# Pacing of the embedding gathers on the GpSimd queue with a filler instruction and its scratch buffer

A Trainium2 kernel in raw Bass, reviewed for correctness before it was run.

## The reference

~~~python
import numpy as np
import jax
import jax.numpy as jnp
def _softmax(x, axis=-1):
    return jax.nn.softmax(x, axis=axis)
def _gelu(x):
    return jax.nn.gelu(x, approximate=True)
def _silu(x):
    return jax.nn.silu(x)
def _sigmoid(x):
    return jax.nn.sigmoid(x)
def _layernorm(x, axis=-1, eps=1e-05):
    m = jnp.mean(x, axis=axis, keepdims=True)
    v = jnp.var(x, axis=axis, keepdims=True)
    return (x - m) / jnp.sqrt(v + eps)
def _scatter_add(tgt, idx, src, axis=0):
    return tgt.at[idx].add(src)
def _segment_sum(src, seg, n):
    return jax.ops.segment_sum(src, seg, n)
kernel_name = 'mk_dlrm_tower_d1_rec_r8_7e560a'
def setup_inputs(seed: int=0):
    np.random.seed(seed)
    _w = jnp.asarray
    def _rec_inputs():
        import jax
        import jax.numpy as jnp
        _tk = jax.random.key(seed)
        dense_ctx = jax.random.normal(jax.random.fold_in(_tk, 190), (512, 16), jnp.float32)
        ids = jnp.stack([jax.random.randint(jax.random.fold_in(_tk, 200 + f), (512,), 0, v, jnp.int32) for f, v in enumerate([1250, 12500, 125000, 12500, 1000, 1250, 1000, 1000, 1250, 12500, 12500, 1250, 12500, 125000, 1000, 125000, 1000, 12500, 1000, 12500, 1000, 12500, 1250, 1250, 1000, 1250, 1000, 1250, 1000, 1250, 1000, 1000])], axis=1)
        tbl_0 = 0.05 * jax.random.normal(jax.random.fold_in(_tk, 500 + 0), (1250, 64), jnp.float32)
        tbl_1 = 0.05 * jax.random.normal(jax.random.fold_in(_tk, 500 + 1), (12500, 64), jnp.float32)
        tbl_2 = 0.05 * jax.random.normal(jax.random.fold_in(_tk, 500 + 2), (125000, 64), jnp.float32)
        tbl_3 = 0.05 * jax.random.normal(jax.random.fold_in(_tk, 500 + 3), (12500, 64), jnp.float32)
        tbl_4 = 0.05 * jax.random.normal(jax.random.fold_in(_tk, 500 + 4), (1000, 64), jnp.float32)
        tbl_5 = 0.05 * jax.random.normal(jax.random.fold_in(_tk, 500 + 5), (1250, 64), jnp.float32)
        tbl_6 = 0.05 * jax.random.normal(jax.random.fold_in(_tk, 500 + 6), (1000, 64), jnp.float32)
        tbl_7 = 0.05 * jax.random.normal(jax.random.fold_in(_tk, 500 + 7), (1000, 64), jnp.float32)
        tbl_8 = 0.05 * jax.random.normal(jax.random.fold_in(_tk, 500 + 8), (1250, 64), jnp.float32)
        tbl_9 = 0.05 * jax.random.normal(jax.random.fold_in(_tk, 500 + 9), (12500, 64), jnp.float32)
        tbl_10 = 0.05 * jax.random.normal(jax.random.fold_in(_tk, 500 + 10), (12500, 64), jnp.float32)
        tbl_11 = 0.05 * jax.random.normal(jax.random.fold_in(_tk, 500 + 11), (1250, 64), jnp.float32)
        tbl_12 = 0.05 * jax.random.normal(jax.random.fold_in(_tk, 500 + 12), (12500, 64), jnp.float32)
        tbl_13 = 0.05 * jax.random.normal(jax.random.fold_in(_tk, 500 + 13), (125000, 64), jnp.float32)
        tbl_14 = 0.05 * jax.random.normal(jax.random.fold_in(_tk, 500 + 14), (1000, 64), jnp.float32)
        tbl_15 = 0.05 * jax.random.normal(jax.random.fold_in(_tk, 500 + 15), (125000, 64), jnp.float32)
        tbl_16 = 0.05 * jax.random.normal(jax.random.fold_in(_tk, 500 + 16), (1000, 64), jnp.float32)
        tbl_17 = 0.05 * jax.random.normal(jax.random.fold_in(_tk, 500 + 17), (12500, 64), jnp.float32)
        tbl_18 = 0.05 * jax.random.normal(jax.random.fold_in(_tk, 500 + 18), (1000, 64), jnp.float32)
        tbl_19 = 0.05 * jax.random.normal(jax.random.fold_in(_tk, 500 + 19), (12500, 64), jnp.float32)
        tbl_20 = 0.05 * jax.random.normal(jax.random.fold_in(_tk, 500 + 20), (1000, 64), jnp.float32)
        tbl_21 = 0.05 * jax.random.normal(jax.random.fold_in(_tk, 500 + 21), (12500, 64), jnp.float32)
        tbl_22 = 0.05 * jax.random.normal(jax.random.fold_in(_tk, 500 + 22), (1250, 64), jnp.float32)
        tbl_23 = 0.05 * jax.random.normal(jax.random.fold_in(_tk, 500 + 23), (1250, 64), jnp.float32)
        tbl_24 = 0.05 * jax.random.normal(jax.random.fold_in(_tk, 500 + 24), (1000, 64), jnp.float32)
        tbl_25 = 0.05 * jax.random.normal(jax.random.fold_in(_tk, 500 + 25), (1250, 64), jnp.float32)
        tbl_26 = 0.05 * jax.random.normal(jax.random.fold_in(_tk, 500 + 26), (1000, 64), jnp.float32)
        tbl_27 = 0.05 * jax.random.normal(jax.random.fold_in(_tk, 500 + 27), (1250, 64), jnp.float32)
        tbl_28 = 0.05 * jax.random.normal(jax.random.fold_in(_tk, 500 + 28), (1000, 64), jnp.float32)
        tbl_29 = 0.05 * jax.random.normal(jax.random.fold_in(_tk, 500 + 29), (1250, 64), jnp.float32)
        tbl_30 = 0.05 * jax.random.normal(jax.random.fold_in(_tk, 500 + 30), (1000, 64), jnp.float32)
        tbl_31 = 0.05 * jax.random.normal(jax.random.fold_in(_tk, 500 + 31), (1000, 64), jnp.float32)
        _rk = jax.random.fold_in(_tk, 7)
        W_top1 = 0.0441942 * jax.random.normal(jax.random.fold_in(_tk, 801), (512, 512), jnp.float32)
        W_top2 = 0.0441942 * jax.random.normal(jax.random.fold_in(_tk, 802), (512, 256), jnp.float32)
        W_top3 = 0.0625 * jax.random.normal(jax.random.fold_in(_tk, 803), (256, 1), jnp.float32)
        b_top1 = jnp.zeros((512,), jnp.float32)
        b_top2 = jnp.zeros((256,), jnp.float32)
        return (dense_ctx, ids, tbl_0, tbl_1, tbl_2, tbl_3, tbl_4, tbl_5, tbl_6, tbl_7, tbl_8, tbl_9, tbl_10, tbl_11, tbl_12, tbl_13, tbl_14, tbl_15, tbl_16, tbl_17, tbl_18, tbl_19, tbl_20, tbl_21, tbl_22, tbl_23, tbl_24, tbl_25, tbl_26, tbl_27, tbl_28, tbl_29, tbl_30, tbl_31, W_top1, b_top1, W_top2, b_top2, W_top3)
    dense_ctx, ids, tbl_0, tbl_1, tbl_2, tbl_3, tbl_4, tbl_5, tbl_6, tbl_7, tbl_8, tbl_9, tbl_10, tbl_11, tbl_12, tbl_13, tbl_14, tbl_15, tbl_16, tbl_17, tbl_18, tbl_19, tbl_20, tbl_21, tbl_22, tbl_23, tbl_24, tbl_25, tbl_26, tbl_27, tbl_28, tbl_29, tbl_30, tbl_31, W_top1, b_top1, W_top2, b_top2, W_top3 = _rec_inputs()
    def _L0_rec_setup():
        import jax, jax.numpy as jnp
        import numpy as np
        key = jax.random.key(seed)
        k1, k2 = jax.random.split(key)
        B, F, D = (512, 32, 64)
        P = F * (F - 1) // 2
        x = jax.random.normal(k1, (B, F, D), dtype=jnp.float32)
        W = jax.random.normal(k2, (P, D, D), dtype=jnp.float32) * (1.0 / np.sqrt(D))
        return {'x': x, 'W': W}
    _L0_rec_all = _L0_rec_setup()
    _L0_rec_in = {k: v for k, v in _L0_rec_all.items() if k in ('W',)}
    del _L0_rec_all
    return {'dense_ctx': dense_ctx, 'ids': ids, 'tbl_0': tbl_0, 'tbl_1': tbl_1, 'tbl_2': tbl_2, 'tbl_3': tbl_3, 'tbl_4': tbl_4, 'tbl_5': tbl_5, 'tbl_6': tbl_6, 'tbl_7': tbl_7, 'tbl_8': tbl_8, 'tbl_9': tbl_9, 'tbl_10': tbl_10, 'tbl_11': tbl_11, 'tbl_12': tbl_12, 'tbl_13': tbl_13, 'tbl_14': tbl_14, 'tbl_15': tbl_15, 'tbl_16': tbl_16, 'tbl_17': tbl_17, 'tbl_18': tbl_18, 'tbl_19': tbl_19, 'tbl_20': tbl_20, 'tbl_21': tbl_21, 'tbl_22': tbl_22, 'tbl_23': tbl_23, 'tbl_24': tbl_24, 'tbl_25': tbl_25, 'tbl_26': tbl_26, 'tbl_27': tbl_27, 'tbl_28': tbl_28, 'tbl_29': tbl_29, 'tbl_30': tbl_30, 'tbl_31': tbl_31, 'W_top1': W_top1, 'b_top1': b_top1, 'W_top2': W_top2, 'b_top2': b_top2, 'W_top3': W_top3, 'L0_rec_W': _L0_rec_in['W']}
def reference(dense_ctx, ids, tbl_0, tbl_1, tbl_2, tbl_3, tbl_4, tbl_5, tbl_6, tbl_7, tbl_8, tbl_9, tbl_10, tbl_11, tbl_12, tbl_13, tbl_14, tbl_15, tbl_16, tbl_17, tbl_18, tbl_19, tbl_20, tbl_21, tbl_22, tbl_23, tbl_24, tbl_25, tbl_26, tbl_27, tbl_28, tbl_29, tbl_30, tbl_31, W_top1, b_top1, W_top2, b_top2, W_top3, L0_rec_W):
    import jax
    import jax.numpy as jnp
    def _L0_rec_ref(x, W):
        import jax, jax.numpy as jnp
        import numpy as np
        F = x.shape[1]
        idx_i, idx_j = np.triu_indices(F, k=1)
        xi = x[:, idx_i, :]
        xj = x[:, idx_j, :]
        left = jnp.einsum('bpd,pde->bpe', xi, W)
        out = jnp.sum(left * xj, axis=-1)
        return out
    e = jnp.stack([tbl_0[ids[:, 0]], tbl_1[ids[:, 1]], tbl_2[ids[:, 2]], tbl_3[ids[:, 3]], tbl_4[ids[:, 4]], tbl_5[ids[:, 5]], tbl_6[ids[:, 6]], tbl_7[ids[:, 7]], tbl_8[ids[:, 8]], tbl_9[ids[:, 9]], tbl_10[ids[:, 10]], tbl_11[ids[:, 11]], tbl_12[ids[:, 12]], tbl_13[ids[:, 13]], tbl_14[ids[:, 14]], tbl_15[ids[:, 15]], tbl_16[ids[:, 16]], tbl_17[ids[:, 17]], tbl_18[ids[:, 18]], tbl_19[ids[:, 19]], tbl_20[ids[:, 20]], tbl_21[ids[:, 21]], tbl_22[ids[:, 22]], tbl_23[ids[:, 23]], tbl_24[ids[:, 24]], tbl_25[ids[:, 25]], tbl_26[ids[:, 26]], tbl_27[ids[:, 27]], tbl_28[ids[:, 28]], tbl_29[ids[:, 29]], tbl_30[ids[:, 30]], tbl_31[ids[:, 31]]], axis=1)
    z = _L0_rec_ref(e, L0_rec_W)
    z = z.reshape(z.shape[0], -1)
    h = jnp.concatenate([z, dense_ctx], axis=1)
    h = jnp.maximum(h @ W_top1 + b_top1, 0.0)
    h = jnp.maximum(h @ W_top2 + b_top2, 0.0)
    y = h @ W_top3
    return y
_drawn_inputs = setup_inputs
def setup_inputs(seed=0):
    import zlib
    import numpy as np
    out = dict(_drawn_inputs(seed))
    spreads = {'b_top1': (0.0, 0.1), 'b_top2': (0.0, 0.1)}
    factors = {}
    for name, (base, spread) in spreads.items():
        noise = np.random.default_rng([zlib.crc32(name.encode()), seed]).standard_normal(out[name].shape)
        drawn = base * np.exp(spread * noise) if base else spread * noise
        out[name] = jnp.asarray(drawn.astype(out[name].dtype))
    for name, factor in factors.items():
        out[name] = (out[name] * factor).astype(out[name].dtype)
    return out
~~~

## The kernel before

This version passed the check below.

~~~python
from contextlib import ExitStack
import numpy as np
import concourse.bass as bass
from concourse import mybir
ALU = mybir.AluOpType
ACT = mybir.ActivationFunctionType
AXIS = mybir.AxisListType
F32 = mybir.dt.float32
I32 = mybir.dt.int32
U32 = mybir.dt.uint32
B, F, D = 512, 32, 64
P = 128
H1, H2 = 512, 256
BT = B // P
NP = F // 2
BANK = 512
GU = 4
PARTS = BT
PB = P
HOT_FIELDS = [4, 6, 7, 14, 16, 18, 20, 24]
FIELDS = [f for f in range(F) if f not in HOT_FIELDS] + HOT_FIELDS
HOT_FROM = NP - len(HOT_FIELDS) // 2
HOT_ROWS, HOT_PER = 1024, 8
HOT_P = HOT_ROWS // HOT_PER
def units(n, *ms):
    return [(n, m) for m in ms]
def strided(n, m):
    return [(n + k, m + k) for k in range(0, NP, 4)]
GROUPS = [
    [(n, None) for n in (1, 3, 5, 7)],
    [(n, None) for n in (9, 11, 13, 15)],
    units(14, 0, 1, 2, 3),
    units(15, 0, 1, 2, 3),
    units(4, 0, 1, 2, 3),
    units(5, 0, 1, 2, 3),
    strided(1, 0),
    units(6, 0, 1, 2, 3),
    strided(2, 0),
    units(7, 0, 1, 2, 3),
    units(14, 4, 5, 6, 7),
    units(15, 4, 5, 6, 7),
    units(8, 0, 1, 2, 3),
    units(8, 4, 5, 6, 7),
    units(9, 0, 1, 2, 3),
    units(9, 4, 5, 6, 7),
    units(10, 0, 1, 2, 3),
    strided(2, 1),
    units(10, 4, 5, 6, 7),
    strided(3, 0),
    units(11, 0, 1, 2, 3),
    units(11, 4, 5, 6, 7),
    units(14, 8, 9, 10, 11),
    units(15, 8, 9, 10, 11),
    units(12, 0, 1, 2, 3),
    units(12, 4, 5, 6, 7),
    units(12, 8, 9, 10, 11),
    units(13, 0, 1, 2, 3),
    units(13, 4, 5, 6, 7),
    units(13, 8, 9, 10, 11),
    strided(3, 1),
    strided(3, 2),
]
NG = len(GROUPS)
ORDER = [
    "h12 h13 h14 h15 t8-10 t11 29C 26C 1C 23A r2 22C r1 2A r1 3A t0-3 27C 20C 24C 14A r1 t6-7 r1 12A 16C r1 7A 18A "
    "31C t4-5 r1 11A 17C 21A 4C 10A r2 30C 15C 19C 0C r2 25C 8C 13A 6C 9C r3 +t8-15 28A 5A",
    "1C 22C r2 23A 26C 29C r1 10A 18A 21A 28A r1 f0 t3-7 z0 15C 25C 13A r2 11A 16D r3 t0-2 2A 9C 5A 27C r1 6C 24C "
    "20C 17C r2 12A 4C 19C s1.16 30C r4 7A 14A 3A 31C r3 +t8-15 0C 8C",
    "29C 26C r2 23A 1C 22C r1 18A 28A 21A 13A f1 z1 25D 10A 11A r2 s2.25 a0.1 a0.3 t0-7 16D 24C 30C 12A r2 2A 14A "
    "19C 15C s2.16 r1 a0.0 27C 17C 8C 31C 7A r3 +t13-15 4C 20C 5A 0C 3A r4 +t8-12 +23A 6C 9C",
    "26D 1C r3 21A 13A 18A 11A r2 28A 22D 29P 10A s3.22 a0.2 15P 12A t0-7 f2 s3.26 z2 b0 20P 27P 19C 8C 30C r2 2A "
    "9P 7A 17C r2 24P 31C 14A 6C r2 0C 4P 25D 5A r2 c0 16D 3A",
    "a1.0 e3 s3.25 a1.3 y3 a1.2 s3.16 a1.1 d2 f3 z3 b1 a2.0 a2.1 a2.2 a2.3 c1 b2 c2",
]
def steps():
    out = []
    for part, line in enumerate(ORDER):
        for word in line.split():
            at = part + word.count("+")
            kind, rest = word.lstrip("+")[0], word.lstrip("+")[1:]
            if kind == "h":
                out.append(("hot", at, int(rest)))
            elif kind == "t":
                ends = [int(n) for n in rest.split("-")]
                out.append(("turn", at, ends[0], ends[-1] - ends[0] + 1))
            elif kind == "r":
                out.append(("reduce", int(rest)))
            elif kind == "s":
                out.append(("sum",) + tuple(int(n) for n in rest.split(".")))
            elif kind == "f":
                out.append(("fold", int(rest)))
            elif kind == "z":
                out.append(("z", int(rest)))
            elif kind in "eyd":
                out.append(({"e": "early fold", "y": "early z", "d": "early l1"}[kind], int(rest)))
            elif kind == "a":
                out.append(("l1",) + tuple(int(k) for k in rest.split(".")))
            elif kind in "bc":
                out.append((f"l{2 + (kind == 'c')}", int(rest)))
            else:
                out.append(("main", at, int(word[:-1]), word[-1]))
    return out
STEPS = steps()
WAY = {step[1:3]: step[3] for step in STEPS if step[0] == "main"}
SEQ = [step[:3] if step[0] == "main" else step for step in STEPS
       if step[0] in ("hot", "turn", "main", "l1", "l2", "l3")]
SLOT = {item: i for i, item in enumerate(SEQ)}
LEFT_BUFS = 3
LAST = PARTS - 1
LAST_SPAN = 2
def places():
    place, before = {}, {}
    free = list(range(LEFT_BUFS))
    had = [None] * LEFT_BUFS
    for step in STEPS:
        item = step[:3] if step[0] == "main" else step
        if step[0] == "early l1":
            place[step] = free.pop(0)
            before[step] = had[place[step]]
        elif step[:2] == ("l1", LAST_SPAN):
            place[item], before[item] = place["early l1", LAST_SPAN], None
        elif item in SLOT:
            s = free.pop(0)
            free.append(s)
            place[item], before[item] = s, had[s]
            had[s] = item
    return place, before
SLOT_OF, BEFORE = places()
TURN_OF = {(item[1], item[2] + i): item for item in SEQ if item[0] == "turn" for i in range(item[3])}
TURN_OF.update({item[1:]: item for item in SEQ if item[0] == "hot"})
MAINS = [item[1:] for item in SEQ if item[0] == "main"]
GOES = {way: [at for at in MAINS if WAY[at] == way] for way in "CADP"}
DVE_SUMS = [step[1:] for step in STEPS if step[0] == "sum"]
COLS_TO = [sum(p <= part for p, _ in GOES["C"]) for part in range(PARTS)]
NACT = len(GOES["A"]) // PARTS
ACT_GROUPS = [g for part, g in GOES["A"] if part == 0]
W_ORDER = [g for part, g in MAINS if part == 0]
GATHERS = [
    [8, 9, 10, 11, 0, 1, 2, 3, 6, 7, 4, 5],
    [8, 9, 10, 11, 12, 13, 14, 15, 4, 5, 6, 7, 3, 0, 1, 2],
    [8, 9, 10, 11, 12, 13, 14, 15, 4, 5, 6, 7, 0, 1, 2, 3],
    [13, 14, 15, 8, 9, 10, 11, 12, 4, 5, 6, 7, 0, 1, 2, 3],
]
ROW_BUFS = 2
AT_ONCE = 8
PACE = 1.0
def fetches():
    out = {}
    todo = [(part, n, h) for part in range(PARTS) for n in GATHERS[part] for h in range(2)][2 * AT_ONCE:]
    last = 0
    for k, (part, n, h) in enumerate(todo):
        free = max(MAINS.index((part - ROW_BUFS, g)) for g in range(NG)) if part >= ROW_BUFS else 0
        last = max(last, free, int(PACE * k))
        out.setdefault(MAINS[last], []).append((part, n, h))
    return out
INSIDE = [g for g in range(NG) if any(m is None for _, m in GROUPS[g])]
LATEST = [g for part, g in reversed(MAINS) if part == LAST and g not in ACT_GROUPS + INSIDE][:16 - NACT]
FIRST = ACT_GROUPS + LATEST
SECOND = [g for g in range(NG) if g not in FIRST]
PLACE = {g: (c, q) for c, gs in enumerate([FIRST, SECOND]) for q, g in enumerate(gs)}
NZ = 4
def z_place(g, half, i, o):
    c, q = PLACE[g]
    return 32 * (2 * (i % 2) + half) + 2 * q + o, 2 * c + i // 2
FOLDED = [[k for k in range(NZ) if any(WAY[part, g] != "C" and PLACE[g][0] == k // 2 for g in range(NG))]
          for part in range(PARTS)]
EARLY = STEPS.index(("early fold", LAST))
assert all(step[0] != "main" or step[2] in FIRST for step in STEPS[EARLY:]) and 2 in FOLDED[LAST]
assert all(step[0] != "main" or step[1] < LAST or step[3] != "C" or step[2] in SECOND for step in STEPS[:EARLY])
STARTS = {next(at for at in GOES["C"] if at[0] == part): part for part in range(PARTS)}
LATE_COLS = [step[1:3] for step in STEPS[EARLY:] if step[0] == "main" and step[3] == "C"]
if LATE_COLS:
    STARTS[LATE_COLS[0]] = LAST + 1
COL_BUFS = 8
ACT_BUFS = 6
DVE_BUFS = 2
POOL_BUFS = 2
SPANS = [slice(0, 2 * PB), slice(2 * PB, 3 * PB), slice(3 * PB, 4 * PB)]
def moving_of(unit, half):
    n, m = unit
    if m is None:
        return n - 1 + half
    return n
def moved(n, m):
    return [n - 1, n] if m is None else [n]
def pair_index(i, j):
    return i * F - i * (i + 1) // 2 + (j - i - 1)
def step_of(group):
    units = [n if m is None else m for n, m in group]
    return units[1] - units[0]
def build(nc, a):
    ctx = ExitStack()
    with ctx:
        def sb(name, shape, dt=F32):
            return ctx.enter_context(nc.sbuf_tensor(name, shape, dt))
        def sem(name):
            return ctx.enter_context(nc.semaphore(name))
        ident = sb("ident", [P, P])
        selector = sb("selector", [P, 62])
        ids = sb("ids", [P, BT, F], I32)
        rows = sb("rows", [P, ROW_BUFS, NP, 2, D])
        xt = sb("xt", [P, 2, NP, PB])
        w = sb("w", [P, NG, GU, P])
        prod_col = sb("prod_col", [P, COL_BUFS, 2, GU, PB])
        prod_act = sb("prod_act", [P, ACT_BUFS, 16, D])
        prod_dve = sb("prod_dve", [P, DVE_BUFS, 16, D])
        dense = sb("dense", [P, 2, B])
        sums = sb("sums", [P, 2, NZ * P])
        prod_pool = sb("prod_pool", [P, POOL_BUFS, 16, D])
        z = sb("z", [P, NZ, B])
        w1 = sb("w1", [P, NZ, H1])
        w2 = sb("w2", [P, H1 // P, H2])
        w3 = sb("w3", [P, H2 // P])
        b1 = sb("b1", [P, H1 // P])
        b2 = sb("b2", [P, H2 // P])
        h1 = sb("h1", [P, H1 // P, 2 * PB])
        h2 = sb("h2", [P, H2 // P, 2 * PB])
        y = sb("y", [P, B // 4])
        row_no = sb("row_no", [HOT_P, HOT_PER], I32)
        row_cast = sb("row_cast", [HOT_P, HOT_PER])
        hot_ids = sb("hot_ids", [P, len(HOT_FIELDS)], I32)
        hot_cast = sb("hot_cast", [P, len(HOT_FIELDS)])
        hot = prod_col[:HOT_P].rearrange("p c h u b -> p (c h u b)").rearrange("p (f k b) -> p f k b", k=HOT_PER, b=PB)
        hot_tables = [t[:HOT_P, i, :].rearrange("p (k d) -> p k d", d=D) for t in (z, w1) for i in range(NZ)]
        left = ctx.enter_context(nc.psum_tensor("left", [P, LEFT_BUFS, 2 * BANK], F32))
        zsum = ctx.enter_context(nc.psum_tensor("zsum", [P, BANK], F32))
        spread_more = ctx.enter_context(nc.psum_tensor("spread_more", [P, BANK], F32))
        ids_loaded = sem("ids_loaded")
        hot_ids_loaded = sem("hot_ids_loaded")
        tables_loaded = [sem(f"tables_loaded{n}") for n in range(HOT_FROM, NP)]
        row_no_ready = sem("row_no_ready")
        hot_casts = sem("hot_casts")
        ids_spread = sem("ids_spread")
        hot_made = sem("hot_made")
        rows_loaded = [[sem(f"rows_loaded{s}_{n}") for n in range(NP)] for s in range(ROW_BUFS)]
        w_loaded = [sem(f"w_loaded{c}") for c in range(NG)]
        dense_zero = sem("dense_zero")
        dense_loaded = sem("dense_loaded")
        mlp_loaded = sem("mlp_loaded")
        ident_zero = sem("ident_zero")
        ident_ready = sem("ident_ready")
        selector_zero = sem("selector_zero")
        selector_ready = sem("selector_ready")
        left_done = sem("left_done")
        left_taken = sem("left_taken")
        reduce_done = sem("reduce_done")
        act_added = sem("act_added")
        dve_summed = sem("dve_summed")
        pool_halved = sem("pool_halved")
        pool_summed = sem("pool_summed")
        sums_zero = sem("sums_zero")
        folded = sem("folded")
        z_done = sem("z_done")
        y_stored = sem("y_stored")
        def quarter(span):
            return slice(span.start // 4, span.stop // 4)
        def cols(part):
            return slice(PB * part, PB * part + PB)
        def slot(item):
            return left[:, SLOT_OF[item], :]
        def spread(i):
            return (zsum, spread_more)[i // 4][:HOT_P, PB * (i % 4):PB * (i % 4) + PB]
        def zsums(pair):
            return zsum[:, 2 * PB * pair:2 * PB * pair + 2 * PB]
        def block_at(k):
            return BANK * (k // 2) + PB * (k % 2)
        def sums_of(part, g):
            c, q = PLACE[g]
            a = sums[:, part % 2, 2 * P * c:2 * P * c + 2 * P]
            return a.rearrange("p (u h r) -> p h u r", u=GU, h=2)[:, :, :, 2 * q:2 * q + 2]
        def gathers(part, n):
            return sum(p % ROW_BUFS == part % ROW_BUFS for p in range(part + 1)) - (
                n >= HOT_FROM and part % ROW_BUFS == 0)
        def count(order, part):
            return sum(p <= part for p, _ in order)
        def summed(part, g):
            way = WAY[part, g]
            if way == "A":
                return act_added, GOES["A"].index((part, g)) + 1
            if way == "P":
                return pool_summed, GOES["P"].index((part, g)) + 1
            return dve_summed, DVE_SUMS.index((part, g)) + 1
        block = ctx.enter_context(nc.Block())
        @block.sync
        def _(sp):
            sp.dma_start(hot_ids[:], a["hot_ids"]).then_inc(hot_ids_loaded, 16)
            sp.dma_start(ids[:], a["ids"].rearrange("(t p) f -> p t f", p=P)).then_inc(ids_loaded, 16)
            for i, f in enumerate(HOT_FIELDS):
                sp.dma_start(hot_tables[i], a[f"tbl_{f}"].rearrange("(p k) d -> p k d", k=HOT_PER)
                             ).then_inc(tables_loaded[i // 2], 16)
            for k, g in enumerate(W_ORDER):
                if k >= 10:
                    sp.wait_ge(rows_loaded[0][GATHERS[0][min((k - 10) // 2 + 1, AT_ONCE - 1)]], 32)
                sp.dma_start(w[:, g, :, :], a["pair_w"][g]).then_inc(w_loaded[g], 16)
            sp.wait_ge(dense_zero, 1)
            for r, u in a["dense_rows"]:
                k = a["dense_rows"].index((r, u))
                sp.dma_start(dense[r:r + 1, u, :], a["dense_t"][k:k + 1, :]).then_inc(dense_loaded, 16)
            sp.wait_ge(left_taken, max(SLOT[item] for item in SEQ if item[0] == "hot") + 1)
            for dst, name in ((w1, "w_top1"), (w2, "w_top2"), (w3, "w_top3"), (b1, "b_top1"), (b2, "b_top2")):
                sp.dma_start(dst[:], a[name]).then_inc(mlp_loaded, 16)
            for i, span in enumerate(SPANS):
                sp.wait_ge(left_taken, SLOT["l3", i] + 1)
                sp.dma_start(a["out"][span, :].rearrange("(q b) o -> q (b o)", q=4), y[::32, quarter(span)]).then_inc(y_stored, 16)
            sp.wait_ge(y_stored, 16 * len(SPANS))
        @block.gpsimd
        def _(pool):
            pool.memset(ident[:], 0.0).then_inc(ident_zero, 1)
            pool.wait_ge(ident_zero, 1)
            pool.affine_select(out=ident[:], in_=ident[:], compare_op=ALU.not_equal, fill=1.0, base=0,
                               pattern=[[-1, P]], channel_multiplier=1).then_inc(ident_ready, 1)
            pool.iota(row_no[:], pattern=[[1, HOT_PER]], base=0, channel_multiplier=HOT_PER).then_inc(row_no_ready, 1)
            pool.wait_ge(ids_loaded, 16)
            def fetch(part, n, h):
                f = FIELDS[2 * n + h]
                pool.indirect_dma_start(
                    out=rows[:, part % ROW_BUFS, n, h, :], out_offset=None,
                    in_=a[f"tbl_{f}"],
                    in_offset=bass.IndirectOffsetOnAxis(ap=ids[:, part, f:f + 1].bitcast(U32), axis=0),
                ).then_inc(rows_loaded[part % ROW_BUFS][n], 16)
            def add_halves(part, g):
                i = GOES["P"].index((part, g))
                prod = prod_pool[:, i % POOL_BUFS, :, :]
                width = D // 2
                halved = 5 * i
                while width > 1:
                    pool.tensor_tensor(prod[:, :, :width], prod[:, :, :width], prod[:, :, width:2 * width], ALU.add
                                       ).then_inc(pool_halved, 1)
                    halved += 1
                    pool.wait_ge(pool_halved, halved)
                    width //= 2
                if part >= 2:
                    pool.wait_ge(folded, part - 1)
                last = prod.rearrange("p (h u o) d -> p h u o d", h=2, o=2)
                pool.tensor_tensor(sums_of(part, g), last[:, :, :, :, 0], last[:, :, :, :, 1], ALU.add
                                   ).then_inc(pool_summed, 1)
            for n in GATHERS[0][:AT_ONCE]:
                for h in range(2):
                    fetch(0, n, h)
            pool.wait_ge(sums_zero, 1)
            after = fetches()
            for part, g in MAINS:
                if WAY[part, g] == "P" or (part, g) in after:
                    pool.wait_ge(left_taken, SLOT["main", part, g] + 1)
                if WAY[part, g] == "P":
                    add_halves(part, g)
                for at in after.get((part, g), []):
                    fetch(*at)
        @block.scalar
        def _(act):
            act.wait_ge(sums_zero, 1)
            act.wait_ge(hot_made, len(HOT_FIELDS))
            for part in range(PARTS):
                if part >= 2:
                    act.wait_ge(folded, part - 1)
                for j, g in enumerate(g for p, g in GOES["A"] if p == part):
                    act.wait_ge(left_taken, SLOT["main", part, g] + 1)
                    for e in range(16):
                        half, i, o = e // 8, e // 2 % 4, e % 2
                        k = 64 * i + 32 * half + 2 * PLACE[g][1] + o
                        p = prod_act[:, (NACT * part + j) % ACT_BUFS, e, :]
                        op = act.activation(p, p, ACT.Copy, accum_out=sums[:, part % 2, k:k + 1])
                    op.then_inc(act_added, 1)
        @block.vector
        def _(dve):
            dve.memset(selector[:], 0.0).then_inc(selector_zero, 1)
            dve.wait_ge(selector_zero, 1)
            dve.memset(selector[0:D, 30:31], 1.0)
            dve.memset(selector[D:P, 31:32], 1.0).then_inc(selector_ready, 1)
            dve.memset(dense[:], 0.0).then_inc(dense_zero, 1)
            dve.memset(sums[:], 0.0).then_inc(sums_zero, 1)
            dve.wait_ge(row_no_ready, 1)
            dve.tensor_copy(row_cast[:], row_no[:]).then_inc(hot_casts, 1)
            dve.wait_ge(hot_ids_loaded, 16)
            dve.tensor_copy(hot_cast[:], hot_ids[:]).then_inc(hot_casts, 1)
            for i in range(len(HOT_FIELDS)):
                if i == 0:
                    dve.wait_ge(hot_casts, 2)
                if i % 4 == 0:
                    dve.wait_ge(ids_spread, min(i + 4, len(HOT_FIELDS)))
                dve.tensor_tensor(hot[:, i, :, :], spread(i).unsqueeze(1).to_broadcast([HOT_P, HOT_PER, PB]),
                                  row_cast[:].unsqueeze(2).to_broadcast([HOT_P, HOT_PER, PB]), ALU.is_equal
                                  ).then_inc(hot_made, 1)
            def take_hot(item):
                _, part, n = item
                dve.tensor_copy(xt[:, part, n, :], slot(item)[:, :PB]).then_inc(left_taken, 1)
            def take_turned(item):
                _, part, n, count = item
                halves = slot(item).rearrange("p (h c) -> p h c", h=2)[:, :, :D * count]
                dve.tensor_copy(xt[:, part % 2, n:n + count, :].rearrange("p n (h b) -> p h n b", h=2),
                                halves.rearrange("p h (n b) -> p h n b", b=D)).then_inc(left_taken, 1)
            def take_row_group(item):
                _, part, g = item
                n, m = GROUPS[g][0]
                way = WAY[part, g]
                ring, bufs, order = {"A": (prod_act, ACT_BUFS, GOES["A"]), "D": (prod_dve, DVE_BUFS, GOES["D"]),
                                     "P": (prod_pool, POOL_BUFS, GOES["P"])}[way]
                i = order.index((part, g))
                if i >= bufs:
                    dve.wait_ge(*summed(*order[i - bufs]))
                out = ring[:, i % bufs, :, :]
                for k in range(m, m + GU):
                    if SLOT[TURN_OF[part, k]] > SLOT[item]:
                        dve.wait_ge(rows_loaded[part % ROW_BUFS][k], 32 * gathers(part, k))
                other = rows[:, part % ROW_BUFS, m:m + GU, :, :].rearrange("p m h d -> p (m h d)")
                dve.tensor_tensor(out.rearrange("p (h j) d -> p h (j d)", h=2),
                                  slot(item).rearrange("p (h j) -> p h j", h=2),
                                  other.unsqueeze(1).to_broadcast([P, 2, BANK]), ALU.mult).then_inc(left_taken, 1)
            def take_col_group(item):
                _, part, g = item
                c = GOES["C"].index((part, g))
                if c >= COL_BUFS:
                    dve.wait_ge(reduce_done, c - COL_BUFS + 1)
                turned = max(SLOT[TURN_OF[part, k]] for n, m in GROUPS[g] for k in moved(n, m))
                others = max([SLOT[TURN_OF[part, m]] for n, m in GROUPS[g] if m is not None], default=turned)
                if others > turned:
                    dve.wait_ge(left_taken, others + 1)
                out = prod_col[:, c % COL_BUFS, :, :, :]
                inp = slot(item).rearrange("p (h u b) -> p h u b", h=2, b=PB)
                n, m = GROUPS[g][0]
                if m is None:
                    other = xt[:, part % 2, n - 1:n - 1 + 2 * GU, :].rearrange("p (u h) b -> p h u b", h=2)
                else:
                    step = step_of(GROUPS[g])
                    other = xt[:, part % 2, m:m + (GU - 1) * step + 1:step, :].unsqueeze(1).to_broadcast([P, 2, GU, PB])
                op = dve.tensor_tensor(out, inp, other, ALU.mult)
                op.then_inc(left_taken, 1)
            def take_l1(item):
                _, i, k = item
                n = SPANS[i].stop - SPANS[i].start
                at = block_at(k) if i == LAST_SPAN else 0
                dve.tensor_scalar(h1[:, k, :n], slot(item)[:, at:at + n], b1[:, k:k + 1], 0.0, ALU.add, ALU.max
                                  ).then_inc(left_taken, 1)
            def take_l2(item):
                _, i = item
                n = SPANS[i].stop - SPANS[i].start
                for k in range(H2 // P):
                    op = dve.tensor_scalar(h2[:, k, :n], slot(item)[:, BANK * k:BANK * k + n], b2[:, k:k + 1], 0.0,
                                           ALU.add, ALU.max)
                op.then_inc(left_taken, 1)
            def take_l3(item):
                _, i = item
                n = SPANS[i].stop - SPANS[i].start
                dve.tensor_copy(y[:, quarter(SPANS[i])], slot(item)[:, :n // 4]).then_inc(left_taken, 1)
            def sum_rows(part, g):
                if DVE_SUMS[0] == (part, g):
                    dve.wait_ge(sums_zero, 1)
                if part >= 2:
                    dve.wait_ge(folded, part - 1)
                dve.wait_ge(left_taken, SLOT["main", part, g] + 1)
                prod = prod_dve[:, GOES["D"].index((part, g)) % DVE_BUFS, :, :]
                dve.tensor_reduce(sums_of(part, g), prod.rearrange("p (h u o) d -> p h u o d", h=2, o=2), AXIS.X, ALU.add
                                  ).then_inc(dve_summed, 1)
            def take_z(part):
                if part == 0:
                    dve.wait_ge(dense_loaded, 16 * NP)
                dve.wait_ge(folded, part + 1 + (part == LAST))
                op = dve.tensor_copy(z[:, :2, cols(part)], zsums(0).rearrange("p (c b) -> p c b", b=PB))
                if part < LAST:
                    op = take_z_inside(part)
                op.then_inc(z_done, 1)
            def take_z_inside(part):
                return dve.tensor_tensor(z[:, 2:, cols(part)], zsums(1).rearrange("p (c b) -> p c b", b=PB),
                                         dense[:, :, cols(part)], ALU.add)
            for step in STEPS:
                kind = step[0]
                if kind in ("reduce", "fold", "early fold", "early l1"):
                    continue
                if kind == "early z":
                    dve.wait_ge(folded, LAST + 1)
                    take_z_inside(LAST).then_inc(z_done, 1)
                    continue
                if kind == "sum":
                    sum_rows(*step[1:])
                    continue
                if kind == "z":
                    take_z(step[1])
                    continue
                item = step[:3] if kind == "main" else step
                if item == ("l1", 0, 0):
                    dve.wait_ge(mlp_loaded, 80)
                both = item[:2] == ("l1", LAST_SPAN) and item[2] % 2 == 0
                dve.wait_ge(left_done, SLOT[item] + 1 + both)
                if kind == "hot":
                    take_hot(item)
                elif kind == "turn":
                    take_turned(item)
                elif kind == "l1":
                    take_l1(item)
                elif kind == "l2":
                    take_l2(item)
                elif kind == "l3":
                    take_l3(item)
                elif step[3] == "C":
                    take_col_group(item)
                else:
                    take_row_group(item)
        @block.tensor
        def _(pe):
            def spread_ids():
                pe.wait_ge(ident_ready, 1)
                pe.wait_ge(hot_casts, 2)
                for i in range(len(HOT_FIELDS)):
                    pe.matmul(spread(i), hot_cast[:, i:i + 1].to_broadcast([P, HOT_P]), ident[:], start=True, stop=True
                              ).then_inc(ids_spread, 1)
            def look_up(item):
                _, part, n = item
                i = 2 * (n - HOT_FROM)
                pe.wait_ge(tables_loaded[n - HOT_FROM], 32)
                pe.wait_ge(hot_made, i + 2)
                for k in range(HOT_PER):
                    for h in range(2):
                        mm = pe.matmul(slot(item)[D * h:D * h + D, :PB], hot_tables[i + h][:, k, :], hot[:, i + h, k, :],
                                       start=(k == 0), stop=(k == HOT_PER - 1), tile_position=(0, D * h))
                mm.then_inc(left_done, 1)
            def turn(item):
                _, part, n, count = item
                for i in range(count):
                    pe.wait_ge(rows_loaded[part % ROW_BUFS][n + i], 32 * gathers(part, n + i))
                    for half in range(2):
                        own = slice(D * half, D * half + D)
                        mm = pe.transpose(slot(item)[:, BANK * half + D * i:BANK * half + D * i + D],
                                          rows[own, part % ROW_BUFS, n + i, :, :].rearrange("p h d -> p (h d)"),
                                          ident[own, own])
                mm.then_inc(left_done, 1)
            def row_group(item):
                _, part, g = item
                n = GROUPS[g][0][0]
                for half in range(2):
                    own = slice(D * half, D * half + D)
                    mm = pe.matmul(slot(item)[:, BANK * half:BANK * half + BANK], xt[own, part % 2, n, :],
                                   w[own, g, :, :], start=True, stop=True)
                mm.then_inc(left_done, 1)
            def col_group(item):
                _, part, g = item
                for i, unit in enumerate(GROUPS[g]):
                    for half in range(2):
                        own = slice(D * half, D * half + D)
                        col = BANK * half + PB * i
                        mm = pe.matmul(slot(item)[:, col:col + PB], w[own, g, i, :],
                                       xt[own, part % 2, moving_of(unit, half), :], start=True, stop=True)
                mm.then_inc(left_done, 1)
            def reduce(c):
                part, g = GOES["C"][c]
                pair, q = PLACE[g]
                pe.wait_ge(left_taken, SLOT["main", part, g] + 1)
                first = (part, g) in STARTS
                if STARTS.get((part, g)):
                    pe.wait_ge(z_done, STARTS[part, g])
                for half in range(2):
                    for odd in range(2):
                        s = 2 * odd + half
                        mm = pe.matmul(zsums(pair)[32 * s:32 * s + 32, :],
                                       selector[:, 30 - 2 * q:62 - 2 * q],
                                       prod_col[:, c % COL_BUFS, half, odd::2, :],
                                       start=first, stop=False, tile_position=(0, 32 * s))
                mm.then_inc(reduce_done, 1)
            def fold(part):
                pe.wait_ge(act_added, NACT * (part + 1))
                if count(DVE_SUMS, part):
                    pe.wait_ge(dve_summed, count(DVE_SUMS, part))
                if count(GOES["P"], part):
                    pe.wait_ge(pool_summed, count(GOES["P"], part))
                if part == LAST:
                    pe.wait_ge(z_done, LAST + 1)
                fold_chunks(part, [k for k in FOLDED[part] if part < LAST or k < 2], part == LAST and not LATE_COLS)
            def early_fold():
                pe.wait_ge(dve_summed, sum(step[0] == "sum" for step in STEPS[:EARLY]))
                pooled = sum(step[0] == "main" and step[3] == "P" for step in STEPS[:EARLY])
                if pooled:
                    pe.wait_ge(pool_summed, pooled)
                fold_chunks(LAST, [k for k in FOLDED[LAST] if k >= 2], False)
            def fold_chunks(part, chunks, start):
                for k in chunks:
                    mm = pe.matmul(zsums(k // 2)[:, PB * (k % 2):PB * (k % 2) + PB],
                                   sums[:, part % 2, P * k:P * k + P], ident[:],
                                   start=start and k == 0, stop=(k == chunks[-1]))
                mm.then_inc(folded, 1)
            def early_layer1():
                pe.wait_ge(mlp_loaded, 80)
                pe.wait_ge(z_done, LAST + 1)
                for k in range(H1 // P):
                    for c in (2, 3):
                        pe.matmul(slot(("early l1", LAST_SPAN))[:, block_at(k):block_at(k) + PB], w1[:, c, P * k:P * k + P],
                                  z[:, c, SPANS[LAST_SPAN]], start=(k % 2 == 0 and c == 2),
                                  stop=False)
            def layer1(item):
                _, i, k = item
                n = SPANS[i].stop - SPANS[i].start
                if i == LAST_SPAN:
                    pe.wait_ge(z_done, PARTS + 1)
                    for c in (0, 1):
                        mm = pe.matmul(slot(item)[:, block_at(k):block_at(k) + PB], w1[:, c, P * k:P * k + P], z[:, c, SPANS[i]],
                                       start=False, stop=(k % 2 == 1 and c == 1))
                else:
                    pe.wait_ge(mlp_loaded, 80)
                    pe.wait_ge(z_done, SPANS[i].stop // PB)
                    for c in range(NZ):
                        mm = pe.matmul(slot(item)[:, :n], w1[:, c, P * k:P * k + P], z[:, c, SPANS[i]],
                                       start=(c == 0), stop=(c == NZ - 1))
                mm.then_inc(left_done, 1)
            def layer2(item):
                _, i = item
                n = SPANS[i].stop - SPANS[i].start
                for k in range(H1 // P):
                    pe.wait_ge(left_taken, SLOT["l1", i, k] + 1)
                    for o in range(H2 // P):
                        mm = pe.matmul(slot(item)[:, BANK * o:BANK * o + n], w2[:, k, P * o:P * o + P], h1[:, k, :n],
                                       start=(k == 0), stop=(k == H1 // P - 1))
                mm.then_inc(left_done, 1)
            def layer3(item):
                _, i = item
                n = SPANS[i].stop - SPANS[i].start
                pe.wait_ge(left_taken, SLOT["l2", i] + 1)
                for k in range(H2 // P):
                    for q in range(4):
                        mm = pe.matmul(slot(item)[32 * q:32 * q + 32, :n // 4], w3[:, k:k + 1].to_broadcast([P, 32]),
                                       h2[:, k, n // 4 * q:n // 4 * q + n // 4],
                                       start=(k == 0), stop=(k == H2 // P - 1), tile_position=(0, 32 * q))
                mm.then_inc(left_done, 1)
            spread_ids()
            reduced = 0
            for step in STEPS:
                kind = step[0]
                if kind in ("sum", "z", "early z"):
                    continue
                if kind == "early fold":
                    early_fold()
                    continue
                if kind == "reduce":
                    for _ in range(step[1]):
                        reduce(reduced)
                        reduced += 1
                    continue
                if kind == "fold":
                    fold(step[1])
                    continue
                item = step[:3] if kind == "main" else step
                if BEFORE[item]:
                    pe.wait_ge(left_taken, SLOT[BEFORE[item]] + 1)
                if kind == "early l1":
                    early_layer1()
                    continue
                if kind == "hot":
                    look_up(item)
                elif kind == "turn":
                    turn(item)
                elif kind == "l1":
                    layer1(item)
                elif kind == "l2":
                    layer2(item)
                elif kind == "l3":
                    layer3(item)
                else:
                    _, part, g, way = step
                    pe.wait_ge(left_taken, max(SLOT[TURN_OF[part, k]] for n, m in GROUPS[g] for k in moved(n, m)) + 1)
                    if part == 0:
                        pe.wait_ge(w_loaded[g], 16)
                    if (part, g) == GOES["C"][0]:
                        pe.wait_ge(selector_ready, 1)
                    if way == "C":
                        col_group(item)
                    else:
                        row_group(item)
def kernel(**inputs):
    import concourse.bacc as bacc
    from concourse.bass_utils import run_bass_kernel_spmd
    w = np.asarray(inputs["L0_rec_W"])
    none = np.zeros((D, D), w.dtype)
    w_top1 = np.asarray(inputs["W_top1"])
    pair_w = np.zeros((NG, P, GU, P), w.dtype)
    row_of = np.zeros((P, NZ), np.int64)
    dense_at = {}
    for g, group in enumerate(GROUPS):
        for i, (n, m) in enumerate(group):
            for half in range(2):
                if m is None:
                    k = n - 1 + half
                    own, others = FIELDS[2 * k + half], [None, None]
                    others[1 - half] = FIELDS[2 * k + 1 - half]
                    place = [len(w) + k] * 2
                else:
                    own, others = FIELDS[2 * n + half], FIELDS[2 * m:2 * m + 2]
                    place = [None, None]
                both = [none, none]
                for o, other in enumerate(others):
                    if other is not None:
                        place[o] = pair_index(min(own, other), max(own, other))
                        both[o] = w[place[o]] if own < other else w[place[o]].T
                pair_w[g, D * half:D * half + D, i] = np.concatenate(both, axis=1)
                for o in range(2):
                    r, c = z_place(g, half, i, o)
                    row_of[r, c] = place[o]
                    if place[o] >= len(w):
                        dense_at[place[o] - len(w)] = (r, c - 2)
    arrays = {f"tbl_{f}": np.asarray(inputs[f"tbl_{f}"]) for f in range(F)}
    for f in HOT_FIELDS:
        tbl = np.zeros((HOT_ROWS, D), arrays[f"tbl_{f}"].dtype)
        tbl[:len(arrays[f"tbl_{f}"])] = arrays[f"tbl_{f}"]
        arrays[f"tbl_{f}"] = tbl
    arrays["ids"] = np.asarray(inputs["ids"])
    arrays["hot_ids"] = arrays["ids"][:PB, HOT_FIELDS]
    arrays["pair_w"] = pair_w
    arrays["dense_t"] = np.asarray(inputs["dense_ctx"]).T
    arrays["w_top1"] = w_top1[row_of]
    arrays["w_top2"] = np.asarray(inputs["W_top2"]).reshape(H1 // P, P, H2).transpose(1, 0, 2)
    arrays["w_top3"] = np.asarray(inputs["W_top3"]).reshape(H2 // P, P).T
    arrays["b_top1"] = np.asarray(inputs["b_top1"]).reshape(H1 // P, P).T
    arrays["b_top2"] = np.asarray(inputs["b_top2"]).reshape(H2 // P, P).T
    arrays = {k: np.ascontiguousarray(v) for k, v in arrays.items()}
    nc = bacc.Bacc("TRN2", target_bir_lowering=False, num_devices=1)
    aps = {k: nc.dram_tensor(f"{k}_dram", v.shape, mybir.dt.from_np(v.dtype), kind="ExternalInput").ap()
           for k, v in arrays.items()}
    aps["out"] = nc.dram_tensor("out_dram", (B, 1), F32, kind="ExternalOutput").ap()
    aps["dense_rows"] = [dense_at[k] for k in range(NP)]
    build(nc, aps)
    arrays = {f"{k}_dram": v for k, v in arrays.items()}
    return run_bass_kernel_spmd(nc, [arrays], core_ids=[0]).results[0]["out_dram"]
~~~

## The change

The GpSimd queue issues the embedding gathers as indirect DMAs, often two or more back to back. The change puts a short fill of a scratch tile, 384 fp32 columns wide, behind every gather. The gathers then leave at a steadier rate and compete less with the pair-weight loads. The scratch tile carries no data, so the arithmetic and the semaphore protocol stay as they were.

~~~diff
--- before.py
+++ after.py
@@ -143,8 +143,9 @@
 ]
 ROW_BUFS = 2
 AT_ONCE = 8
 PACE = 1.0
+SPACER = 384
 def fetches():
     out = {}
     todo = [(part, n, h) for part in range(PARTS) for n in GATHERS[part] for h in range(2)][2 * AT_ONCE:]
     last = 0
@@ -219,8 +220,9 @@
         row_no = sb("row_no", [HOT_P, HOT_PER], I32)
         row_cast = sb("row_cast", [HOT_P, HOT_PER])
         hot_ids = sb("hot_ids", [P, len(HOT_FIELDS)], I32)
         hot_cast = sb("hot_cast", [P, len(HOT_FIELDS)])
+        spacer = sb("spacer", [P, SPACER])
         hot = prod_col[:HOT_P].rearrange("p c h u b -> p (c h u b)").rearrange("p (f k b) -> p f k b", k=HOT_PER, b=PB)
         hot_tables = [t[:HOT_P, i, :].rearrange("p (k d) -> p k d", d=D) for t in (z, w1) for i in range(NZ)]
         left = ctx.enter_context(nc.psum_tensor("left", [P, LEFT_BUFS, 2 * BANK], F32))
         zsum = ctx.enter_context(nc.psum_tensor("zsum", [P, BANK], F32))
@@ -317,8 +319,9 @@
                     out=rows[:, part % ROW_BUFS, n, h, :], out_offset=None,
                     in_=a[f"tbl_{f}"],
                     in_offset=bass.IndirectOffsetOnAxis(ap=ids[:, part, f:f + 1].bitcast(U32), axis=0),
                 ).then_inc(rows_loaded[part % ROW_BUFS][n], 16)
+                pool.memset(spacer[:], 0.0)
             def add_halves(part, g):
                 i = GOES["P"].index((part, g))
                 prod = prod_pool[:, i % POOL_BUFS, :, :]
                 width = D // 2
~~~

## The check

The check is the build for the chip, then a run in the instruction-level simulator with its race detector on. The run must end, and the outputs must be finite and agree with the reference within bounds. The ways it can end:

A. it passes
B. a data race: two accesses to the same memory (SBUF, PSUM or DRAM) that nothing orders, a PSUM bank conflict among them
C. a semaphore race: a wait that different increments can meet, or an increment or clear that is not ordered with a wait and can change what the wait sees
D. deadlock or hang: instructions wait on each other for ever, whether the build finds the cycle, the simulator stops, or the run times out
E. NaN or inf turns up in an output or on the way
F. wrong values: finite, but they differ from the reference by more than the check allows
G. a read of memory that was never written or still holds another tile's data, or an access out of bounds
H. the build refuses the kernel: no space, an operand or instruction that the hardware rules do not allow, or a check of the builder such as low-precision accumulation
I. the chip stops the program with an error

## The review, before the run

**New buffer, `spacer`.** The only accesses are `pool.memset(spacer[:], 0.0)` at the end of `fetch`. Nothing reads the tile, so it cannot put a wrong value or a NaN into the output.

It is written once per `fetch`. Part 0 has 12 pairs and the other parts have 16 each, so there are 2·12 + 3·32 = 120 writes of the same 384 columns on all 128 partitions. The memset carries no `then_inc`, and Pool never waits for it.

The first sixteen come from `for n in GATHERS[0][:AT_ONCE]: for h in range(2): fetch(0, n, h)`. There the Pool stream is gather, memset, gather, memset, with no wait anywhere. The gather's `then_inc(rows_loaded...)` is a DMA completion and says nothing about the memset in front of it. Later calls may follow `pool.wait_ge(left_taken, ...)`, but that semaphore is raised by VectorE and does not show that a Pool memset has ended.

So memset k and memset k+1 are write after write on the same bytes, with queue order only.

**Does queue order count?** The passing code suggests that it does not:
- `dve.memset(selector[:], 0.0).then_inc(selector_zero, 1)` is followed by `dve.wait_ge(selector_zero, 1)` before the next memset into `selector`, on the same engine.
- `sum_rows` has `dve.wait_ge(sums_zero, 1)` before VectorE's first reduce into `sums`, which VectorE itself had cleared. That is again a pure same-engine overwrite.
- Pool waits on `ident_zero` and `pool_halved` between its own dependent instructions.

The two `selector` column memsets go without a wait between them, but they are disjoint. The single `then_inc` on the last of sixteen activations covers writes to disjoint columns. No VectorE, ScalarE or GpSimd pair in the old code overwrites the same bytes on order alone.

The Trainium skill's page "GPSIMD Engine Reference" says that consecutive Pool instructions are not a barrier between the Q7 cores. Each core stays on its own 16 partitions, so identical zero fills would be harmless on silicon. A detector that works on accesses and semaphores does not weigh the values.

**Space.** The old tensors add up to about 208,800 bytes per partition. `w` takes 65,536, `prod_col` 32,768, `prod_act` 24,576, and `rows` and `xt` 16,384 each. `spacer` adds 1,536, giving about 210,330. The usable size is about 208 KiB (224 − 16 KiB), so it fits with roughly 2.5 KB left, even with small padding.

**Operands.** An fp32 SBUF memset on GpSimd is legal; `ident` is already filled that way. No PSUM is touched, so no bank conflict is added.

**Semaphores.** No increment or wait was added. `rows_loaded` still receives 32 per pair, which matches `32 * gathers(part, n)`. `pool_halved` and `pool_summed` count as before.

**Deadlock.** A memset waits for nothing, so it only delays Pool. The weight-load waits on `rows_loaded[0][...]` need pairs among the first eight, which are still issued before Pool's waits on `sums_zero` and `left_taken`. `pool_summed` comes later, but its consumers wait on the count. No new cycle appears.

**Gather hazards.** Reuse of `rows` is still guarded by `left_taken` in the `MAINS` loop. `ids` is still guarded by `ids_loaded`. The memset touches neither.

**Numerics.** Unchanged.

**Least trusted place.** The unsignalled `pool.memset(spacer[:], 0.0)`, repeated on one buffer. The very first two calls (pair 8, h = 0 and h = 1) already form the unordered pair. The remaining doubt is whether the detector takes same-queue overwrites as ordered; the waits on `selector_zero` and `sums_zero` speak against that.

Chances: A 0.24, B 0.70, C 0.01, D 0.01, E 0.00, F 0.01, G 0.01, H 0.02, I 0.00.

Forecast: B.

## The result

The version failed with a data race.

~~~text
RaceCondition: Single-core race (core 0)
WRITE(spacer) without proper synchronization with prior op WRITE(spacer) which is Pool instruction #10, but this WRITE is only synchronized with Pool instructions through #5.
Prior Instruction I-158 :  PL Memset out=[dt.float32@spacer_set:[[384, 128], [1, 384]]] mode=Const constant=0 
Current Instruction I-162 :  PL Memset out=[dt.float32@spacer_set:[[384, 128], [1, 384]]] mode=Const constant=0 
~~~

## The repair

A later version passed the same check. Against the failing version:

~~~diff
--- before.py
+++ after.py
@@ -253,6 +253,7 @@
         sums_zero = sem("sums_zero")
         folded = sem("folded")
         z_done = sem("z_done")
+        spaced = sem("spaced")
         y_stored = sem("y_stored")
         def quarter(span):
             return slice(span.start // 4, span.stop // 4)
@@ -313,6 +314,7 @@
                                pattern=[[-1, P]], channel_multiplier=1).then_inc(ident_ready, 1)
             pool.iota(row_no[:], pattern=[[1, HOT_PER]], base=0, channel_multiplier=HOT_PER).then_inc(row_no_ready, 1)
             pool.wait_ge(ids_loaded, 16)
+            begun = [0]
             def fetch(part, n, h):
                 f = FIELDS[2 * n + h]
                 pool.indirect_dma_start(
@@ -320,7 +322,10 @@
                     in_=a[f"tbl_{f}"],
                     in_offset=bass.IndirectOffsetOnAxis(ap=ids[:, part, f:f + 1].bitcast(U32), axis=0),
                 ).then_inc(rows_loaded[part % ROW_BUFS][n], 16)
-                pool.memset(spacer[:], 0.0)
+                begun[0] += 1
+                if begun[0] > 1:
+                    pool.wait_ge(spaced, begun[0] - 1)
+                pool.memset(spacer[:], 0.0).then_inc(spaced, 1)
             def add_halves(part, g):
                 i = GOES["P"].index((part, g))
                 prod = prod_pool[:, i % POOL_BUFS, :, :]
~~~

## Which parts matter

Each of these was run through the same check:

- only the part of the repair at lines 256 to 256 (from `y_stored = sem("y_stored")`) of the failing version: failed with a data race, as before
- only the part of the repair at lines 316 to 316 (from `def fetch(part, n, h):`) of the failing version: failed with a data race, as before
- the repair without its part at lines 323 to 323 (from `pool.memset(spacer[:], 0.0)`) of the failing version: failed with a data race, as before

## Why

**The fault.** The change puts `pool.memset(spacer[:], 0.0)` at the end of `fetch`. The memset has no `then_inc`, and no wait in `fetch` refers to an earlier one. `spacer` is a single tile of 384 columns on 128 partitions, and every call writes all of it.

`fetch` runs 16 times in the opening loop over `GATHERS[0][:AT_ONCE]`. It runs another 104 times in the `MAINS` loop, since `fetches()` drops the first 16 of 2·(12 + 16 + 16 + 16) = 120 entries. In the opening loop the Pool stream is gather, memset, gather, memset, with nothing in between.

The gather's `then_inc(rows_loaded[part % ROW_BUFS][n], 16)` reports the DMA. It does not report the memset in front of it, and Pool never waits for it here.

The last wait before that loop is `pool.wait_ge(ids_loaded, 16)`, which a load issued from `sp` raises. The only earlier wait of Pool on its own work is `pool.wait_ge(ident_zero, 1)`. Neither can say that a `spacer` memset has finished.

**The message.** Both instructions are printed with the same output, `spacer_set:[[384, 128], [1, 384]]`, so this is a write after a write over the same bytes. The prior write is Pool instruction #10, and the current one is ordered only after Pool instructions through #5. Being later in the Pool stream did not count as order. I-158 (which is #10) and I-162 both come from the one line that writes `spacer`. Which calls of `fetch` they are, and which instruction #5 is, is not settled by what is printed.

**The repair.** The part at line 323 adds `begun[0] += 1`, the guarded `pool.wait_ge(spaced, begun[0] - 1)`, and `.then_inc(spaced, 1)` on the memset. Call 1 does not wait. Call k waits for `spaced` ≥ k − 1, which is reached only when the previous k − 1 memsets have all completed. Call 120 waits for 119.

Each memset is therefore ordered after all the earlier ones. Each wait also stands behind its producers in the same stream, so no deadlock arises. This is a real order between the two accesses, not a way round the detector.

**The parts.**
- The semaphore declaration `spaced = sem("spaced")` alone fails as before.
- The counter `begun = [0]` alone fails as before.
- The repair without its part at line 323 fails as before.

So this repair does not work without the part at line 323, which holds the wait and the increment, and the other two lines remove nothing by themselves. They only define the names that line 323 uses. Line 323 without them would refer to undefined names (not run). The increment without the wait, and the wait without the increment, were not run; from the code, the second would leave call 2 waiting for a count that nobody raises.

The width `SPACER = 384` shows in the printed operands, but the complaint is about missing order, not about the size of `spacer` or its place in SBUF.

**Not settled.** The runs do not show whether the filler spaced the gathers as meant, or what the added waits cost in time.

## On a chip

Harm to the output is unlikely: every memset writes the same 0.0, and no line reads `spacer`. The Trainium skill's page "GPSIMD Engine Reference" says consecutive Pool instructions do not hold the Q7 cores together, but for ordinary work each core keeps to its own 16 partitions, so no order of these writes would leave anything but zeros. This rests on the code and that page; no chip run is shown.

## The review in hindsight

The review named the fault, the line and the letter. The step that decided it was following the opening loop as Pool would issue it ("gather, memset, gather, memset, with no wait anywhere"). It then asked what `rows_loaded` and `left_taken` report. That showed that the gather's increment reports the DMA, not the memset before it.

It also kept two questions apart: identical zero fills would be harmless on silicon, but a detector "does not weigh the values". The run bears out the second; the first was not run on a chip.

Its ground for holding that queue order does not count was indirect. The waits on `selector_zero` and `sums_zero` in the passing code fit that rule, but a wait that is present does not prove that it was required. The review left 0.24 on a pass for this reason, and the message now settles the point for Pool: the later write was ordered only through #5, although #10 stands before it in the same queue.

The SBUF sum and the unchanged `rows_loaded` counts agree with the repaired version passing, with the same tile and the same number of gathers.

## What to carry to other kernels

When a change adds an instruction that writes a scratch tile inside a helper called many times, treat the tile as any other reused buffer, even if nothing reads it. Look for a completion increment on each write and a wait for it before the next, on the same engine too: the run shows that Pool queue order did not order two memsets. A neighbouring DMA's semaphore reports that DMA, not the write beside it in the queue, and declaring a semaphore changes nothing until an instruction increments it and another waits on it.
